# A change to a kernel

A Trainium2 kernel in Tile for eight cores. Each change is traced through the code before it is run; then its result is given, and at the end why.

## The inputs

From the reference program:

~~~python
kernel_name = 'mk_prb_d1_jaxref_r4_b561d4'
_drawn_inputs = setup_float32
def setup_float32(seed: int=0):
    np.random.seed(seed)
    _w = jnp.asarray
    def _L0_attn_setup():
        import jax, jax.numpy as jnp
        import numpy as np
        D_MODEL = 512
        NUM_HEADS = 16
        DK = D_MODEL // NUM_HEADS
        key = jax.random.key(0)
        kx, kq, kk, kv, ko = jax.random.split(key, 5)
        s = 1.0 / np.sqrt(D_MODEL)
        return {'x': jax.random.normal(kx, (4, 512, D_MODEL), dtype=jnp.float32), 'Wq': jax.random.normal(kq, (D_MODEL, D_MODEL), dtype=jnp.float32) * s, 'Wk': jax.random.normal(kk, (D_MODEL, D_MODEL), dtype=jnp.float32) * s, 'Wv': jax.random.normal(kv, (D_MODEL, D_MODEL), dtype=jnp.float32) * s, 'Wo': jax.random.normal(ko, (D_MODEL, D_MODEL), dtype=jnp.float32) * s}
    _L0_attn_in = _L0_attn_setup()
    def _L0_ffn_setup():
        import jax, jax.numpy as jnp
        import numpy as np
        B, S, H, I = (1, 64, 512, 1536)
        def _quantized_matmul(x, w, scale):
            wq = w.astype(jnp.float8_e4m3fn).astype(x.dtype)
            y = jnp.einsum('bsi,io->bso', x, wq)
            return y * scale
        key = jax.random.key(0)
        ks = jax.random.split(key, 7)
        return {'x': jax.random.normal(ks[0], (B, S, H), dtype=jnp.float32), 'gate_w': jax.random.normal(ks[1], (H, I), dtype=jnp.float32) * 0.02, 'up_w': jax.random.normal(ks[2], (H, I), dtype=jnp.float32) * 0.02, 'down_w': jax.random.normal(ks[3], (I, H), dtype=jnp.float32) * 0.02, 'gate_scale': jax.random.uniform(ks[4], (I,), dtype=jnp.float32, minval=0.5, maxval=1.5), 'up_scale': jax.random.uniform(ks[5], (I,), dtype=jnp.float32, minval=0.5, maxval=1.5), 'down_scale': jax.random.uniform(ks[6], (H,), dtype=jnp.float32, minval=0.5, maxval=1.5)}
    _L0_ffn_in = _L0_ffn_setup()
    _d = {'L0_attn_x': _L0_attn_in['x'], 'L0_attn_Wq': _L0_attn_in['Wq'], 'L0_attn_Wk': _L0_attn_in['Wk'], 'L0_attn_Wv': _L0_attn_in['Wv'], 'L0_attn_Wo': _L0_attn_in['Wo'], 'L0_ffn_gate_w': _L0_ffn_in['gate_w'], 'L0_ffn_up_w': _L0_ffn_in['up_w'], 'L0_ffn_down_w': _L0_ffn_in['down_w'], 'L0_ffn_gate_scale': _L0_ffn_in['gate_scale'], 'L0_ffn_up_scale': _L0_ffn_in['up_scale'], 'L0_ffn_down_scale': _L0_ffn_in['down_scale']}
    _x0 = _d['L0_attn_x']
    _d['L0_attn_x'] = jax.random.normal(jax.random.fold_in(jax.random.key(0), 1), (4, 1024, 512), dtype=_x0.dtype)
    del _x0
    return _d
def setup_float32(seed=0):
    import zlib
    import numpy as np
    out = dict(_drawn_inputs(seed))
    spreads = {}
    factors = {}
    for name, (base, spread) in spreads.items():
        noise = np.random.default_rng([zlib.crc32(name.encode()), seed]).standard_normal(out[name].shape)
        drawn = base * np.exp(spread * noise) if base else spread * noise
        out[name] = jnp.asarray(drawn.astype(out[name].dtype))
    for name, factor in factors.items():
        out[name] = (out[name] * factor).astype(out[name].dtype)
    return out
def setup_inputs():
    return {k: jnp.asarray(v).astype(jnp.bfloat16) for k, v in setup_float32(0).items()}
~~~

## The kernel

This version passes the check below.

~~~python
import contextlib
from concourse import mybir
import concourse.bass as bass
from concourse.masks import make_identity
from concourse.libnrt import PhysicalAddress, get_dma_mask_from_physical, logical_to_physical_core_id
BF = mybir.dt.bfloat16
F32 = mybir.dt.float32
I16 = mybir.dt.int16
I32 = mybir.dt.int32
AX = mybir.AxisListType
ALU = mybir.AluOpType
ACT = mybir.ActivationFunctionType
GROUPS = [list(range(8))]
def input_shard_spec():
    return {
        "L0_attn_x": (("core_a", "core_b"), None, None),
        "L0_attn_Wq": ("hbm", None),
        "L0_attn_Wk": ("hbm", None),
        "L0_attn_Wv": ("hbm", None),
        "L0_ffn_gate_w": (("core_a", "core_b"), "hbm"),
        "L0_ffn_up_w": (("core_a", "core_b"), "hbm"),
        "L0_ffn_down_w": (("core_a", "core_b"), "hbm"),
        "L0_ffn_gate_scale": ("hbm",),
        "L0_ffn_up_scale": ("hbm",),
        "L0_ffn_down_scale": ("hbm",),
    }
FULL = {0: [[(0, 0, 0, 512)], [(1, 128, 0, 384), (3, 384, 384, 128)]],
        1: [[(k, 0, 0, 512)] for k in range(5)] + [[(5, 128, 0, 384), (7, 384, 384, 128)]]}
def rounds_of(c):
    own = [[(g, *e) for e in rnd] for g in range(2) for rnd in FULL[c]]
    both = [[(g, 4 * c + 2, 256, 256 * g, 256) for g in range(2)]]
    at = len(own) if c == 0 else len(FULL[c])
    return own[:at] + both + own[at:]
def phys_of(arm, r):
    return logical_to_physical_core_id(arm.logical - arm.logical % 8 + r, arm.node_id_4, trn_type="TRN2")
def route(arm, src, dst):
    return get_dma_mask_from_physical(phys_of(arm, src), phys_of(arm, dst))
def ones_in(mask):
    return bin(mask).count("1")
def kernel(tc, ins, outs):
    with tc.manual_schedule(engines=None):
        kernel_body(tc, ins, outs)
def kernel_body(tc, ins, outs):
    nc = tc.nc
    x = ins["L0_attn_x"]
    out = outs[0]
    with contextlib.ExitStack() as st:
        sb = st.enter_context(tc.tile_pool(name="sb", bufs=1))
        work = st.enter_context(tc.tile_pool(name="work", bufs=3))
        ppool = st.enter_context(tc.tile_pool(name="pp", bufs=10))
        ps = st.enter_context(tc.tile_pool(name="ps", bufs=4, space=bass.MemoryType.PSUM))
        pss = st.enter_context(tc.tile_pool(name="pss", bufs=1, space=bass.MemoryType.PSUM))
        qpool = st.enter_context(tc.tile_pool(name="qpool", bufs=1))
        early_st = contextlib.ExitStack()
        early = early_st.enter_context(tc.tile_pool(name="early", bufs=1))
        x_sb = sb.tile([128, 8, 512], BF, name="x_sb")
        wnat = {n: early.tile([128, 2, 512], BF, name=n + "n") for n in ("Wq", "Wk", "Wv")}
        def loadx(eng, t, n):
            eng.dma_start(out=x_sb[:, t:t + n, :],
                          in_=x[0, 128 * t:128 * (t + n), :].rearrange("(t p) d -> p t d", p=128))
        def loadw(eng, n):
            eng.dma_start(out=wnat[n][:], in_=ins["L0_attn_" + n][:, :].rearrange("(t p) d -> p t d", p=128))
        loadx(nc.sync, 0, 1)
        loadx(nc.scalar, 1, 1)
        loadx(nc.sync, 2, 1)
        loadx(nc.scalar, 3, 1)
        loadw(nc.sync, "Wq")
        loadw(nc.scalar, "Wk")
        loadw(nc.sync, "Wv")
        gl = early.tile([128, 768], BF, name="gl")
        ul = early.tile([128, 768], BF, name="ul")
        dl = qpool.tile([128, 3, 256], BF, name="dl")
        gsb = early.tile([128, 768], BF, name="gsb")
        usb = early.tile([128, 768], BF, name="usb")
        dsb = qpool.tile([128, 256], BF, name="dsb")
        won = early.tile([128, 4, 2, 256], BF, name="won")
        wo_v = ins["L0_attn_Wo"][:, :].rearrange("(t p) d -> p t d", p=128)
        loadx(nc.sync, 4, 2)
        loadx(nc.scalar, 6, 2)
        nc.sync.dma_start(out=gl[:], in_=ins["L0_ffn_gate_w"][:, :])
        nc.sync.dma_start(out=gsb[:], in_=ins["L0_ffn_gate_scale"][:].partition_broadcast(128))
        nc.sync.dma_start(out=ul[:], in_=ins["L0_ffn_up_w"][:, :])
        nc.sync.dma_start(out=usb[:], in_=ins["L0_ffn_up_scale"][:].partition_broadcast(128))
        nc.sync.dma_start(out=dl[:], in_=ins["L0_ffn_down_w"][:, :].rearrange("(a p) d -> p a d", p=128))
        nc.sync.dma_start(out=dsb[:], in_=ins["L0_ffn_down_scale"][:].partition_broadcast(128))
        ident = sb.tile([128, 128], BF, name="ident")
        make_identity(nc, ident[:])
        mhalf = sb.tile([128, 1], F32, name="mhalf")
        nc.gpsimd.memset(mhalf[:], -0.5)
        warm = sb.tile([128, 1], F32, name="warm")
        nc.scalar.activation(out=warm[:], in_=mhalf[:], func=ACT.Exp)
        V = sb.tile([128, 8, 8, 33], BF, name="V")
        nc.gpsimd.memset(V[:, :, :, 32:33], 1.0)
        pid = nc.partition_id()
        h = pid % 2
        nc.sync.dma_start(out=won[:, :, 0, :], in_=wo_v[:, :, bass.ds(h * 256, 256)])
        nc.sync.dma_start(out=won[:, :, 1, :], in_=wo_v[:, :, bass.ds((1 - h) * 256, 256)])
        gq = sb.tile([128, 768], BF, name="gq")
        uq = sb.tile([128, 768], BF, name="uq")
        dq = sb.tile([128, 3, 256], BF, name="dq")
        gw = sb.tile([128, 8, 768], BF, name="gw")
        uw = sb.tile([128, 8, 768], BF, name="uw")
        dw = sb.tile([128, 8, 768], BF, name="dw")
        snd = [sb.tile([128, 256], BF, name=f"snd{j}") for j in range(4)]
        rcv = [sb.tile([128, 256], BF, name=f"rcv{j}") for j in range(4)]
        osb = [sb.tile([128, 512], BF, name=f"osb{j}") for j in range(4)]
        og = [sb.tile([128, 7, 512], BF, name=f"og{j}") for j in range(4)]
        shared = [t[:] for t in (gw, uw, dw, *rcv, *og)]
        cc = st.enter_context(tc.collective(replica_groups=GROUPS, shared_outs=shared, sems=16))
        def bcast(dst, src, k):
            cc.remote_dma_broadcast_einops(dst, src, remote_sem=cc.sems[k], repeat="R p f -> S p R f")
            cc.wait_inc(cc.sems[k], 16, acquire=[dst])
        def send(arm, dst_ap, src_ap, k, dst):
            me = arm.logical % 8
            pa = PhysicalAddress.from_phys(phys_of(arm, dst))
            cc.remote_dma(dst_ap, src_ap, remote_sem=cc.sems[k], pid=pa.pnc, routing_id=pa.rid,
                          dma_engine_mask=route(arm, me, dst))
        def evac(dst, src, eng):
            if eng == "v":
                nc.vector.tensor_copy(dst, src)
            else:
                nc.scalar.copy(dst, src)
        wT = {n: sb.tile([128, 4, 256], BF, name=n + "T") for n in wnat}
        WoT = sb.tile([128, 4, 512], BF, name="WoT")
        def transpose4(dst, src, eng):
            p = ps.tile([128, 4, 128], BF, name="tp", tag="ps")
            for k in range(4):
                nc.tensor.transpose(p[:, k, :], src[:, 128 * k:128 * k + 128], ident[:])
            evac(dst, p[:], eng)
        def transpose_w(n, o, eng):
            transpose4(wT[n][:, :, 128 * o:128 * o + 128], wnat[n][:, o, :], eng)
        def transpose_wo(o, eng):
            transpose4(WoT[:, :, 128 * o:128 * o + 128], won[:, o].rearrange("p s c -> p (s c)"), eng)
        xnT = sb.tile([128, 4, 1024], BF, name="xnT")
        xown = sb.tile([128, 4, 4, 128], BF, name="xown")
        mvs, rss, xns = {}, {}, {}
        s6s, ves = {}, {}
        def ln_stats(t):
            s6s[t] = work.tile([128, 6], F32, name="s6")
            nc.vector.bn_stats(s6s[t][:], x_sb[:, t, :])
        def ln_aggr(t):
            mvs[t] = work.tile([128, 2], F32, name="mv", bufs=4)
            nc.vector.bn_aggr(mvs[t][:], s6s[t][:])
        def ln_rstd(t):
            ve = work.tile([128, 1], F32, name="ve")
            nc.vector.tensor_scalar(ve[:], mvs[t][:, 1:2], 1e-5, None, op0=ALU.add)
            rss[t] = work.tile([128, 1], F32, name="rs", bufs=4)
            nc.gpsimd.tensor_tensor(rss[t][:], ve[:], mhalf[:], op=ALU.pow)
        def ln_norm(t):
            xns[t] = early.tile([128, 512], BF, name="xn", bufs=6)
            nc.vector.tensor_scalar(xns[t][:], x_sb[:, t, :], mvs[t][:, 0:1], rss[t][:], op0=ALU.subtract, op1=ALU.mult)
        def ln_t(t, eng):
            transpose4(xnT[:, :, 128 * t:128 * t + 128], xns[t][:], eng)
        QTT = sb.tile([128, 2048], BF, name="QTT")
        KTT = sb.tile([128, 2048], BF, name="KTT")
        QT = [QTT[:, 0:1024], QTT[:, 1024:2048]]
        KT = [KTT[:, 0:1024], KTT[:, 1024:2048]]
        def qk(n, dst, g, lo, w, eng):
            p = ps.tile([128, 512], F32, name="mm", tag="ps")
            for k in range(4):
                nc.tensor.matmul(p[:, 0:w], lhsT=wT[n][:, k, 128 * g:128 * g + 128], rhs=xnT[:, k, lo:lo + w],
                                 start=(k == 0), stop=(k == 3))
            evac(dst[g][:, lo:lo + w], p[:, 0:w], eng)
        def vproj(t, eng):
            p = ps.tile([128, 256], F32, name="mmv", tag="ps")
            for k in range(4):
                nc.tensor.matmul(p[:], lhsT=xnT[:, k, 128 * t:128 * t + 128], rhs=wT["Wv"][:, k, :],
                                 start=(k == 0), stop=(k == 3))
            evac(V[:, t, :, 0:32], p[:].rearrange("p (h d) -> p h d", h=8), eng)
        MAGIC = float(1.5 * 2.0 ** 20)
        qtmp = {}
        def quant_a(src, nm):
            e = qpool.tile([128, 768], I16, name="qe")
            nc.vector.tensor_scalar(e[:], src.bitcast(I16), 0x7F80, None, op0=ALU.bitwise_and)
            qtmp[nm] = e2 = qpool.tile([128, 768], BF, name="qe2", bufs=2)
            nc.vector.tensor_scalar(e2[:], e[:].bitcast(BF), 2.0 ** -6, MAGIC, op0=ALU.max, op1=ALU.mult)
        def quant_b(src, nm, eng):
            t = qpool.tile([128, 768], F32, name="qt")
            eng.tensor_tensor(t[:], src, qtmp[nm][:], op=ALU.add)
            qtmp[nm, "r"] = r = qpool.tile([128, 768], BF, name="qr")
            eng.tensor_tensor(r[:], t[:], qtmp[nm][:], op=ALU.subtract)
        def quant_c(dst, scale, nm):
            r = qtmp[nm, "r"]
            rv = r[:].rearrange("p (a c) -> p a c", a=3) if nm == "d" else r[:]
            nc.vector.tensor_tensor(dst, rv, scale, op=ALU.mult)
        Pt = {}
        def score_round(c, rnd):
            s = pss.tile([128, 4, 512], F32, name="sc")
            for (g, kt, qo, po, w) in rnd:
                for hh in range(4):
                    r = slice(32 * hh, 32 * hh + 32)
                    nc.tensor.matmul(s[:, hh, po:po + w], lhsT=KT[g][r, 128 * kt:128 * kt + 128],
                                     rhs=QT[g][r, 512 * c + qo:512 * c + qo + w], start=True, stop=True)
            pt = ppool.tile([128, 4, 512], BF, name="pt")
            nc.scalar.activation(out=pt[:], in_=s[:], func=ACT.Exp, scale=float(32 ** -0.5))
            for (g, kt, qo, po, w) in rnd:
                if kt >= 4 * c:
                    nc.gpsimd.affine_select(out=pt[:, :, po:po + 128], in_=pt[:, :, po:po + 128],
                                            pattern=[[0, 4], [1, 128]], compare_op=ALU.is_ge, fill=0.0,
                                            base=0, channel_multiplier=-1)
                Pt[g, c, kt] = (pt, po - qo)
        RC = sb.tile([128, 2, 8, 4, 1], F32, name="RC")
        an = sb.tile([128, 8, 2, 4, 32], BF, name="an")
        anf = an[:].rearrange("p t g h d -> p (t g h) d")
        def av(g, t0):
            c = t0 // 4
            p = ps.tile([128, 2, 4, 33], F32, name="av", tag="ps")
            for b in range(2):
                t = t0 + b
                for hh in range(4):
                    for kt in range(t + 1):
                        pt, d = Pt[g, c, kt]
                        q0 = 128 * (t - 4 * c) + d
                        nc.tensor.matmul(p[:, b, hh, :], lhsT=pt[:, hh, q0:q0 + 128], rhs=V[:, kt, 4 * g + hh, :],
                                         start=(kt == 0), stop=(kt == t))
            rc = RC[:, g, t0:t0 + 2]
            nc.vector.reciprocal(rc, p[:, :, :, 32:33])
            nc.vector.tensor_tensor(an[:, t0:t0 + 2, g], p[:, :, :, 0:32], rc.to_broadcast([128, 2, 4, 32]), op=ALU.mult)
        onec = sb.tile([128, 1], BF, name="onec")
        nc.gpsimd.memset(onec[:], 1.0)
        N_SUMS = 128 * 64
        def check_sums():
            rc = RC[:].rearrange("p g t h o -> p (g t h o)")
            lo = work.tile([128, 64], F32, name="lo")
            nc.vector.tensor_scalar(lo[:], rc, 1e-30, None, op0=ALU.is_ge)
            ok = work.tile([128, 64], BF, name="ok")
            nc.vector.scalar_tensor_tensor(ok[:], rc, 1e20, lo[:], op0=ALU.is_le, op1=ALU.mult)
            return ok
        def count_sums(ok):
            p = ps.tile([1, 64], F32, name="cnt", tag="ps")
            nc.tensor.matmul(p[:], lhsT=onec[:], rhs=ok[:], start=True, stop=True)
            cnt = work.tile([1, 1], I32, name="cnti")
            with nc.allow_low_precision("a count below 2**14"):
                nc.vector.tensor_reduce(cnt[:], p[:], axis=AX.X, op=ALU.add)
            return cnt
        def attention_true_max():
            sc = float(32 ** -0.5)
            ki = ppool.tile([128, 1024], I32, name="ki", tag="pt")
            nc.gpsimd.iota(ki[:], pattern=[[1, 1024]], base=0, channel_multiplier=-1)
            kp = ppool.tile([128, 1024], F32, name="kp", tag="pt")
            nc.vector.tensor_copy(kp[:], ki[:])
            with tc.For_i(0, 2, 1, hint_engines=()) as g:
                first = work.tile([128, 1], F32, name="first")
                nc.vector.memset(first[:], 0.0)
                with tc.For_i(0, 8, 1, hint_engines=()) as t:
                    pen = ppool.tile([128, 1024], F32, name="pen", tag="pt")
                    nc.vector.tensor_scalar(pen[:], kp[:], first[:], -3.0e38, op0=ALU.is_gt, op1=ALU.mult)
                    nc.vector.tensor_scalar(first[:], first[:], 128.0, None, op0=ALU.add)
                    for hh in range(4):
                        r = slice(32 * hh, 32 * hh + 32)
                        s = pss.tile([128, 4, 512], F32, name="sc")
                        sp = s[:, 0:2, :].rearrange("p a b -> p (a b)")
                        qkh = ppool.tile([32, 1152], BF, name="qkh", tag="pt")
                        nc.vector.tensor_copy(qkh[:, 0:128], QTT[r, bass.ds(g * 1024 + t * 128, 128)])
                        nc.vector.tensor_copy(qkh[:, 128:1152], KTT[r, bass.ds(g * 1024, 1024)])
                        for c in range(2):
                            nc.tensor.matmul(s[:, c, :], lhsT=qkh[:, 0:128], rhs=qkh[:, 128 + 512 * c:640 + 512 * c],
                                             start=True, stop=True)
                        sf = ppool.tile([128, 1024], F32, name="sf", tag="pt")
                        nc.vector.tensor_tensor(sf[:], sp, pen[:], op=ALU.add)
                        nb = work.tile([128, 1], F32, name="nb")
                        nc.vector.tensor_reduce(nb[:], sf[:], axis=AX.X, op=ALU.max)
                        nc.vector.tensor_scalar(nb[:], nb[:], -sc, None, op0=ALU.mult)
                        pr = ppool.tile([128, 1024], BF, name="pr", tag="pt")
                        nc.scalar.activation(out=pr[:], in_=sf[:], func=ACT.Exp, scale=sc, bias=nb[:])
                        tp = s[:, 2, :].bitcast(BF).rearrange("p (a b) -> p a b", a=8)
                        for kt in range(8):
                            nc.tensor.transpose(tp[:, kt, :], pr[:, 128 * kt:128 * kt + 128], ident[:])
                        prT = ppool.tile([128, 8, 128], BF, name="prT", tag="pt")
                        nc.vector.tensor_copy(prT[:], tp)
                        pa = s[:, 3, 0:33]
                        for kt in range(8):
                            nc.tensor.matmul(pa.unsqueeze(1), lhsT=prT[:, kt, :], rhs=V[:, kt, bass.ds(g * 4 + hh, 1), :],
                                             start=(kt == 0), stop=(kt == 7))
                        rc = work.tile([128, 1], F32, name="rc1")
                        nc.vector.reciprocal(rc[:], pa[:, 32:33])
                        nc.vector.tensor_scalar(anf[:, bass.ds(t * 8 + g * 4 + hh, 1), :], pa[:, 0:32].unsqueeze(1), rc[:], None,
                                                op0=ALU.mult)
        keep = {}
        def exchange(j):
            p = ps.tile([128, 2, 2, 128], BF, name="tpa", tag="ps")
            for b in range(2):
                for g in range(2):
                    nc.tensor.transpose(p[:, b, g, :], an[:, 2 * j + b, g].rearrange("p h d -> p (h d)"), ident[:])
            pv = p[:].rearrange("p b g q -> p b (g q)")
            keep[j] = late.tile([128, 256], BF, name=f"keep{j}")
            nc.vector.tensor_copy(snd[j][:].unsqueeze(1), pv[:, bass.ds(1 - h, 1), :])
            nc.vector.tensor_copy(keep[j][:].unsqueeze(1), pv[:, bass.ds(h, 1), :])
        def exchange_send(js):
            for arm in tc.SwitchCoreId([mybir.EngineType.Pool], n=256):
                me = arm.logical % 8
                for j in js:
                    send(arm, rcv[j][:], snd[j][:], 3 + j, me ^ 1)
                for j in js:
                    cc.wait_inc(cc.sems[3 + j], ones_in(route(arm, me ^ 1, me)), acquire=[rcv[j][:]])
        gwv = gw[:].rearrange("p (k s) c -> p k s c", k=4)
        uwv = uw[:].rearrange("p (k s) c -> p k s c", k=4)
        dwv = dw[:].rearrange("p (r s) (a c) -> p r a s c", r=4, a=3)
        xo = xown[:].rearrange("p k j t -> p k (j t)")
        hT = []
        pgs = {}
        def take_own(k):
            nc.vector.tensor_copy(xown[:, k].unsqueeze(2),
                                  xnT[:, k, :].rearrange("p (j s t) -> p j s t", j=4, s=2)[:, :, bass.ds(h, 1), :])
        def ffn_gate(m):
            hf, cc0 = m // 6, (m % 6) * 128
            pgs[m] = pg = ps.tile([128, 512], F32, name="mmg", tag="ps")
            for k in range(4):
                nc.tensor.matmul(pg[:], lhsT=gwv[:, k, hf, cc0:cc0 + 128], rhs=xo[:, k, :], start=(k == 0), stop=(k == 3))
            th = work.tile([128, 512], F32, name="th", bufs=2)
            nc.scalar.activation(out=th[:], in_=pg[:], func=ACT.Tanh, scale=0.5)
            sg = pgs[m] = work.tile([128, 512], F32, name="sg", bufs=2)
            nc.vector.scalar_tensor_tensor(sg[:], th[:], 1.0, pg[:], op0=ALU.add, op1=ALU.mult)
        held = []
        def ffn_up(m, hold=False):
            hf, cc0 = m // 6, (m % 6) * 128
            pu = ps.tile([128, 512], F32, name="mmu", tag="ps")
            for k in range(4):
                nc.tensor.matmul(pu[:], lhsT=uwv[:, k, hf, cc0:cc0 + 128], rhs=xo[:, k, :], start=(k == 0), stop=(k == 3))
            def rest():
                nc.vector.scalar_tensor_tensor(hT[m][:], pgs[m][:], 0.5, pu[:], op0=ALU.mult, op1=ALU.mult)
            held.append(rest) if hold else rest()
        def final(j, lo, w):
            p = ps.tile([128, 512], F32, name="mmo", tag="ps")
            pv = p[:, 0:w] if w < 512 else p[:].rearrange("p (s c) -> p s c", s=2)
            for m in range(12):
                rhs = dwv[:, m // 3, m % 3, lo // 256, lo % 256:lo % 256 + w] if w < 512 else dwv[:, m // 3, m % 3, :, :]
                nc.tensor.matmul(pv, lhsT=hT[m][:, 128 * j:128 * j + 128], rhs=rhs, start=(m == 0), stop=False)
            for k in range(4):
                src = keep[j] if k < 2 else rcv[j]
                nc.tensor.matmul(p[:, 0:w], lhsT=src[:, 128 * (k % 2):128 * (k % 2) + 128], rhs=WoT[:, k, lo:lo + w],
                                 start=False, stop=(k == 3))
            nc.vector.tensor_tensor(osb[j][:, lo:lo + w].unsqueeze(1), p[:, 0:w].unsqueeze(1),
                                    x_sb[:, bass.ds(2 * j + h, 1), lo:lo + w], op=ALU.add)
        def out_send(j, lo, w, k):
            ov = out[:, 256 * j:256 * j + 256, lo:lo + w].rearrange("b (s p) d -> p b s d", p=128)
            hi = lo + w
            for arm in tc.SwitchCoreId([mybir.EngineType.Pool, mybir.EngineType.SP, mybir.EngineType.Activation], n=256):
                me = arm.logical % 8
                if me:
                    send(arm, og[j][:, me - 1, lo:hi], osb[j][:, lo:hi], k, 0)
                else:
                    cc.wait_entry_barrier(synchronizes=[])
                    cc.wait_inc(cc.sems[k], sum(ones_in(route(arm, r, 0)) for r in range(1, 8)), acquire=[og[j][:, :, lo:hi]])
                    nc.sync.dma_start(out=out[0, 256 * j:256 * j + 128, lo:hi], in_=osb[j][:, lo:hi])
                    nc.sync.dma_start(out=ov[:, 1:4, 0, :], in_=og[j][:, 1:7:2, lo:hi])
                    nc.scalar.dma_start(out=ov[:, :, 1, :], in_=og[j][:, 0:7:2, lo:hi])
        warm_ps = pss.tile([128, 4, 512], F32, name="sc")
        wv_ = warm_ps[:].rearrange("p a b -> p (a b)").bitcast(BF)
        def spin(n):
            for i in range(n):
                nc.tensor.transpose(wv_[:, 128 * (i % 8):128 * (i % 8) + 128], ident[:], ident[:])
        spin(32)
        ln_stats(0)
        ln_stats(1)
        ln_aggr(0)
        ln_stats(2)
        ln_rstd(0)
        ln_aggr(1)
        ln_rstd(1)
        ln_stats(3)
        ln_norm(0)
        ln_aggr(2)
        ln_norm(1)
        ln_rstd(2)
        ln_aggr(3)
        ln_rstd(3)
        ln_norm(2)
        ln_norm(3)
        ln_stats(4)
        ln_stats(5)
        ln_aggr(4)
        ln_stats(6)
        ln_rstd(4)
        ln_aggr(5)
        ln_rstd(5)
        transpose_w("Wq", 0, "s")
        spin(8)
        transpose_w("Wk", 0, "s")
        spin(4)
        ln_t(0, "s")
        spin(4)
        ln_t(1, "s")
        spin(10)
        ln_t(2, "s")
        qk("Wq", QT, 0, 0, 256, "s")
        ln_t(3, "s")
        qk("Wk", KT, 0, 0, 256, "s")
        spin(4)
        qk("Wq", QT, 0, 256, 256, "s")
        qk("Wk", KT, 0, 256, 256, "s")
        ln_norm(4)
        ln_aggr(6)
        ln_stats(7)
        ln_rstd(6)
        ln_norm(5)
        ln_aggr(7)
        ln_rstd(7)
        ln_norm(6)
        quant_a(gl[:], "g")
        ln_norm(7)
        NPS, NP = 4, 10
        SEM = 0.12
        clk = {"pe": 10.3, "s": 10.5, "v": 13.7, "p": 12.9}
        slots = [0.0] * NPS
        slot_i = [0]
        psl = [0.0] * NP
        done = {("q", 0, 0): 10.5, ("k", 0, 0): 10.5, ("n", 4): 11.0, ("n", 5): 12.0, ("n", 6): 12.8, ("n", 7): 13.8, "ga": 13.5}
        INF = 1e9
        def dep(needs):
            return max([0.0] + [done.get(n, INF) for n in needs])
        class U:
            def __init__(self, name, fn, pe, ev, needs=(), after=0.0):
                self.name, self.fn, self.pe, self.ev, self.needs, self.after = name, fn, pe, ev, needs, after
            def start(self):
                return max(clk["pe"], dep(self.needs), slots[slot_i[0] % NPS], self.after)
            def emit(self):
                s0 = self.start()
                end = clk["pe"] = s0 + self.pe
                eng = min(self.ev, key=lambda e: max(clk[e], end + SEM) + self.ev[e])
                self.fn(eng)
                fin = clk[eng] = max(clk[eng], end + SEM) + self.ev[eng]
                slots[slot_i[0] % NPS] = fin + SEM
                slot_i[0] += 1
                done[self.name] = fin + SEM
        class Gate(U):
            def emit(self):
                s0 = self.start()
                end = clk["pe"] = s0 + self.pe
                self.fn("s")
                clk["s"] = max(clk["s"], end + SEM) + 0.48
                fin = clk["v"] = max(clk["v"], clk["s"] + SEM) + 0.6
                slots[slot_i[0] % NPS] = fin + SEM
                slot_i[0] += 1
                done[self.name] = end
                done[self.name + ("sg",)] = fin
        class Round:
            def __init__(self, c, rnd, i):
                self.c, self.rnd, self.i = c, rnd, i
                self.gs = {e[0] for e in rnd}
            def start(self):
                need = [(n, g, self.c) for n in "qk" for g in self.gs]
                return max(clk["pe"], dep(need), done.get("sc", 0.0), psl[self.i % NP])
            def emit(self):
                end = clk["pe"] = self.start() + 0.47
                score_round(self.c, self.rnd)
                fin = clk["s"] = max(clk["s"], end + SEM) + 1.76
                done["sc"] = fin + SEM
                psl[self.i % NP] = INF
                users[self.i % NP] = {(g, self.c) for g in self.gs}
                for (g, kt, qo, po, w) in self.rnd:
                    if kt >= 4 * self.c:
                        fin = clk["p"] = max(clk["p"], fin + SEM) + 0.58
                    done["p", g, self.c, kt] = fin + SEM
        users = {}
        class AV(U):
            def emit(self):
                U.emit(self)
                _, g, t0 = self.name
                if t0 % 4 == 2:
                    for i, left in users.items():
                        if (g, t0 // 4) in left:
                            left.discard((g, t0 // 4))
                            if not left:
                                psl[i] = clk["pe"] + SEM
        class B:
            def __init__(self, name, fn, eng, cost, needs=(), delay=0.0):
                self.name, self.fn, self.eng, self.cost, self.needs, self.delay = name, fn, eng, cost, needs, delay
            def start(self):
                return max(clk[self.eng], dep(self.needs))
            def emit(self):
                fin = clk[self.eng] = self.start() + self.cost
                self.fn()
                done[self.name] = fin + SEM + self.delay
        V512, V512F = {"v": 0.33, "s": 0.48}, {"v": 0.6, "s": 0.48}
        rounds = [Round(c, rnd, i) for i, (c, rnd) in enumerate((c, rnd) for c in range(2) for rnd in rounds_of(c))]
        qu = lambda n, dst, g, c: U((n[1], g, c), lambda e: qk(n, dst, g, 512 * c, 512, e), 1.05, V512F,
                                    [("x", t) for t in range(4 * c, 4 * c + 4)] + (["wq1", "wk1"] if g else []))
        for t in range(4):
            done["x", t] = 9.0
        lnt = lambda t: U(("x", t), lambda e: ln_t(t, e), 0.27, V512, [("n", t)])
        vp = lambda t: U(("v", t), lambda e: vproj(t, e), 0.54, {"v": 0.33, "s": 0.32}, ["wv0", "wv1", ("x", t)])
        avu = lambda g, t0: AV(("av", g, t0), lambda e: av(g, t0), 0.1 * (2 * t0 + 3) + 0.1, {"v": 0.65},
                               [("p", g, t0 // 4, kt) for kt in range(t0 + 2)] + [("v", kt) for kt in range(t0 + 2)])
        units = [U(f"w{n}1", lambda e, n=n: transpose_w("W" + n, 1, e), 0.27, V512) for n in "qk"]
        units += [qu("Wq", QT, 1, 0), qu("Wk", KT, 1, 0)]
        units += [lnt(t) for t in range(4, 8)]
        units += [U(f"wv{o}", lambda e, o=o: transpose_w("Wv", o, e), 0.27, V512, after=9.0) for o in range(2)]
        units += [qu("Wq", QT, 0, 1), qu("Wk", KT, 0, 1)]
        units += [vp(t) for t in range(4)]
        units += [qu("Wq", QT, 1, 1), qu("Wk", KT, 1, 1)]
        units += [avu(g, t0) for g in range(2) for t0 in (0, 2)]
        units += [vp(t) for t in range(4, 8)]
        units += [U(("wo", o), lambda e, o=o: transpose_wo(o, e), 0.27, V512, after=16.0) for o in range(4)]
        units += [avu(g, t0) for g in range(2) for t0 in (4, 6)]
        for m in range(12):
            units.append(Gate(("fg", m), lambda e, m=m: ffn_gate(m), 1.05, None, ["gw", "late", "xo"]))
            units.append(U(("fu", m), lambda e, m=m: ffn_up(m, hold[0]), 1.05, {"v": 0.6}, ["uw", ("fg", m), ("fg", m)]))
        dlf = dl[:].rearrange("p a c -> p (a c)")
        dqf = dq[:].rearrange("p a c -> p (a c)")
        dscale = dsb[:].unsqueeze(1).to_broadcast([128, 3, 256])
        bg = [B("gb", lambda: quant_b(gl[:], "g", nc.gpsimd), "p", 3.4, ["ga"]),
              B("ua", lambda: quant_a(ul[:], "u"), "v", 0.7),
              B("gc", lambda: (quant_c(gq[:], gsb[:], "g"), bcast(gw[:], gq[:], 0)), "v", 0.47, ["gb"]),
              B("ub", lambda: quant_b(ul[:], "u", nc.gpsimd), "p", 3.4, ["ua", "gc"]),
              B("uc", lambda: (quant_c(uq[:], usb[:], "u"), bcast(uw[:], uq[:], 1)), "v", 0.47, ["ub"]),
               B("xo", lambda: [take_own(k) for k in range(4)], "v", 0.8, [("x", t) for t in range(4, 8)]),
               B("da", lambda: quant_a(dlf, "d"), "v", 0.7, ["xo", "uc", ("fu", 3)]),
               B("db", lambda: quant_b(dlf, "d", nc.vector), "v", 1.9, ["da"]),
               B("dc", lambda: (quant_c(dq[:], dscale, "d"), bcast(dw[:], dqf, 2)), "v", 0.47, ["db"])]
        def open_late():
            nonlocal late
            early_st.close()
            late = st.enter_context(tc.tile_pool(name="late", bufs=1, reuse_waits="tile"))
            hT.extend(late.tile([128, 512], BF, name=f"hT{m}") for m in range(12))
        late = None
        bg.append(B("late", open_late, "p", 0.0, ["xo", "uc", "wv0", "wv1"] + [("wo", o) for o in range(4)]))
        bgs = [[b for b in bg if b.eng == "v"], [b for b in bg if b.eng == "p"]]
        def attention_left():
            return rounds or any(u.name[0] == "av" for u in units)
        hold = [False]
        def tail_steps():
            ok = check_sums()
            yield
            yield
            cnt = count_sums(ok)
            slot_i[0] += 1
            yield
            hold[0] = True
            yield
            hold[0] = False
            n_ok = nc.values_load(cnt[:], min_val=0, max_val=N_SUMS)
            with tc.If(n_ok < N_SUMS):
                attention_true_max()
            for j in range(4):
                exchange(j)
            exchange_send([0, 1, 2, 3])
            for fn in held:
                fn()
            yield
        steps = tail_steps()
        while rounds or units or any(bgs):
            if not attention_left():
                next(steps, None)
            if "gc" in done and "gw" not in done:
                done["gw"] = done["gc"] + 6.0
            if "uc" in done and "uw" not in done:
                done["uw"] = max(done["uc"] + 6.0, done["gw"] + 4.5)
            pick = None
            if rounds and rounds[0].start() <= clk["pe"] + 0.3:
                pick = rounds[0]
            else:
                cands = [u for u in units if u.start() < INF] + rounds[:1]
                cands = [u for u in cands if u.start() < INF]
                soon = [u for u in cands if u.start() <= clk["pe"] + 0.05]
                pick = soon[0] if soon else min(cands, key=lambda u: u.start(), default=None)
            t_pick = pick.start() if pick else INF
            ready = [b for b in bgs if b and b[0].start() < INF and b[0].start() <= t_pick + 0.8]
            if ready:
                ready[0].pop(0).emit()
                continue
            assert pick is not None
            (units if pick in units else rounds).remove(pick)
            pick.emit()
        for _ in steps:
            pass
        for k, (j, lo, w) in enumerate([(0, 0, 256), (0, 256, 256), (1, 0, 256), (1, 256, 256), (2, 0, 256), (2, 256, 256), (3, 0, 256),
                                        (3, 256, 128), (3, 384, 128)], 7):
            final(j, lo, w)
            out_send(j, lo, w, k)
~~~

## The check

Each version is built for the chip and then run in the instruction-level simulator with its race detector on. The run must end, and the outputs must be finite and agree with the reference within bounds. A version can fail by a data race, a semaphore race, a deadlock, NaN or inf, wrong values, a read of memory that it has not written, or a refusal by the build. The simulator fills memory that was never written with NaN and refuses most reads of bytes that still belong to an earlier tile. Tile gives a tile its slot at its first write; tiles of one tag take their slots in the order in which the code first writes them, while other ready work may be reordered; a deadlock over slots is found when the kernel is built.

## Change 1, to the kernel above

~~~diff
--- before.py
+++ after.py
@@ -75,8 +75,8 @@
         dsb = qpool.tile([128, 256], BF, name="dsb")
         won = early.tile([128, 4, 2, 256], BF, name="won")
         wo_v = ins["L0_attn_Wo"][:, :].rearrange("(t p) d -> p t d", p=128)
-        loadx(nc.sync, 4, 2)
-        loadx(nc.scalar, 6, 2)
+        loadx(nc.scalar, 4, 2)
+        loadx(nc.sync, 6, 2)
         nc.sync.dma_start(out=gl[:], in_=ins["L0_ffn_gate_w"][:, :])
         nc.sync.dma_start(out=gsb[:], in_=ins["L0_ffn_gate_scale"][:].partition_broadcast(128))
         nc.sync.dma_start(out=ul[:], in_=ins["L0_ffn_up_w"][:, :])
@@ -106,7 +106,7 @@
         osb = [sb.tile([128, 512], BF, name=f"osb{j}") for j in range(4)]
         og = [sb.tile([128, 7, 512], BF, name=f"og{j}") for j in range(4)]
         shared = [t[:] for t in (gw, uw, dw, *rcv, *og)]
-        cc = st.enter_context(tc.collective(replica_groups=GROUPS, shared_outs=shared, sems=16))
+        cc = st.enter_context(tc.collective(replica_groups=GROUPS, shared_outs=shared, sems=15))
         def bcast(dst, src, k):
             cc.remote_dma_broadcast_einops(dst, src, remote_sem=cc.sems[k], repeat="R p f -> S p R f")
             cc.wait_inc(cc.sems[k], 16, acquire=[dst])
@@ -367,13 +367,6 @@
         ln_rstd(3)
         ln_norm(2)
         ln_norm(3)
-        ln_stats(4)
-        ln_stats(5)
-        ln_aggr(4)
-        ln_stats(6)
-        ln_rstd(4)
-        ln_aggr(5)
-        ln_rstd(5)
         transpose_w("Wq", 0, "s")
         spin(8)
         transpose_w("Wk", 0, "s")
@@ -381,31 +374,22 @@
         ln_t(0, "s")
         spin(4)
         ln_t(1, "s")
-        spin(10)
+        spin(4)
         ln_t(2, "s")
         qk("Wq", QT, 0, 0, 256, "s")
-        ln_t(3, "s")
+        ln_t(3, "v")
         qk("Wk", KT, 0, 0, 256, "s")
-        spin(4)
+        transpose_w("Wv", 0, "v")
+        transpose_w("Wv", 1, "v")
         qk("Wq", QT, 0, 256, 256, "s")
         qk("Wk", KT, 0, 256, 256, "s")
-        ln_norm(4)
-        ln_aggr(6)
-        ln_stats(7)
-        ln_rstd(6)
-        ln_norm(5)
-        ln_aggr(7)
-        ln_rstd(7)
-        ln_norm(6)
-        quant_a(gl[:], "g")
-        ln_norm(7)
         NPS, NP = 4, 10
         SEM = 0.12
-        clk = {"pe": 10.3, "s": 10.5, "v": 13.7, "p": 12.9}
+        clk = {"pe": 10.0, "s": 10.1, "v": 9.2, "p": 7.4}
         slots = [0.0] * NPS
         slot_i = [0]
         psl = [0.0] * NP
-        done = {("q", 0, 0): 10.5, ("k", 0, 0): 10.5, ("n", 4): 11.0, ("n", 5): 12.0, ("n", 6): 12.8, ("n", 7): 13.8, "ga": 13.5}
+        done = {("q", 0, 0): 10.2, ("k", 0, 0): 10.2, "wv0": 8.9, "wv1": 9.3}
         INF = 1e9
         def dep(needs):
             return max([0.0] + [done.get(n, INF) for n in needs])
@@ -484,10 +468,9 @@
                                [("p", g, t0 // 4, kt) for kt in range(t0 + 2)] + [("v", kt) for kt in range(t0 + 2)])
         units = [U(f"w{n}1", lambda e, n=n: transpose_w("W" + n, 1, e), 0.27, V512) for n in "qk"]
         units += [qu("Wq", QT, 1, 0), qu("Wk", KT, 1, 0)]
+        units += [vp(t) for t in range(4)]
         units += [lnt(t) for t in range(4, 8)]
-        units += [U(f"wv{o}", lambda e, o=o: transpose_w("Wv", o, e), 0.27, V512, after=9.0) for o in range(2)]
         units += [qu("Wq", QT, 0, 1), qu("Wk", KT, 0, 1)]
-        units += [vp(t) for t in range(4)]
         units += [qu("Wq", QT, 1, 1), qu("Wk", KT, 1, 1)]
         units += [avu(g, t0) for g in range(2) for t0 in (0, 2)]
         units += [vp(t) for t in range(4, 8)]
@@ -499,7 +482,15 @@
         dlf = dl[:].rearrange("p a c -> p (a c)")
         dqf = dq[:].rearrange("p a c -> p (a c)")
         dscale = dsb[:].unsqueeze(1).to_broadcast([128, 3, 256])
-        bg = [B("gb", lambda: quant_b(gl[:], "g", nc.gpsimd), "p", 3.4, ["ga"]),
+        def stats(t):
+            ln_stats(t)
+            ln_aggr(t)
+            ln_rstd(t)
+        st_ = lambda t: B(("st", t), lambda: stats(t), "v", 0.8, delay=0.75)
+        nm_ = lambda t: B(("n", t), lambda: ln_norm(t), "v", 0.33, [("st", t)])
+        bg = [st_(4), st_(5), nm_(4), st_(6), nm_(5), st_(7), nm_(6), nm_(7),
+              B("ga", lambda: quant_a(gl[:], "g"), "v", 0.7),
+              B("gb", lambda: quant_b(gl[:], "g", nc.gpsimd), "p", 3.4, ["ga"]),
               B("ua", lambda: quant_a(ul[:], "u"), "v", 0.7),
               B("gc", lambda: (quant_c(gq[:], gsb[:], "g"), bcast(gw[:], gq[:], 0)), "v", 0.47, ["gb"]),
               B("ub", lambda: quant_b(ul[:], "u", nc.gpsimd), "p", 3.4, ["ua", "gc"]),
@@ -565,6 +556,6 @@
         for _ in steps:
             pass
         for k, (j, lo, w) in enumerate([(0, 0, 256), (0, 256, 256), (1, 0, 256), (1, 256, 256), (2, 0, 256), (2, 256, 256), (3, 0, 256),
-                                        (3, 256, 128), (3, 384, 128)], 7):
+                                        (3, 256, 256)], 7):
             final(j, lo, w)
             out_send(j, lo, w, k)
~~~

### Trace

1. Hunks, in order.
 - `loadx` for tiles 4-5 moves to the ACT queue, and 6-7 to the SP queue. Both write `x_sb`.
 - `sems=16` becomes 15.
 - The early block of `ln_stats`/`ln_aggr`/`ln_rstd` for t = 4..6 goes. It touches tags `s6`, `mv`, `ve`, `rs`.
 - `spin(10)` becomes `spin(4)`, `ln_t(3)` evacuates on VectorE, and the later `spin(4)` is replaced by two `transpose_w("Wv", ...)`, which touch tag `ps` and `wT["Wv"]`.
 - The early `ln_norm(4..7)`, the last statistics and `quant_a(gl[:], "g")` go.
 - `clk` and `done` get new starting values.
 - The Wv units are removed and `vp(0..3)` moves ahead of `lnt(4..7)`.
 - `bg` gains `st_`, `nm_` and "ga".
 - The last two 128-column output pieces become `(3, 256, 256)`.

2. Semaphores: does any index reach 15? `bcast` uses k = 0, 1, 2. `exchange_send` uses `3 + j`, so 3..6. The final list now holds (0,0), (0,256), (1,0), (1,256), (2,0), (2,256), (3,0), (3,256): eight pieces from 7, so 7..14. Fifteen semaphores give indices 0..14. Each k has one waiting place, so removing the old ninth piece takes its send and its wait away together.

3. The merged piece: does it cover the columns and fit? In `final(3, 256, 256)`, `w < 512`, so `pv = p[:, 0:256]` and the right operand is `dwv[:, m // 3, m % 3, 1, 0:256]`. `WoT[:, k, 256:512]` and `osb[3][:, 256:512]` agree. The accumulation starts at m = 0 and stops at k = 3 over the same 256 columns. In `out_send`, `hi = 512`; senders write `og[3][:, me - 1, 256:512]`, and core 0 waits for the sum of the seven routes' engine counts before the two DMAs that read `og`. Columns 0..511 of j = 3 are covered once.

4. Loads: `x_sb` tiles 4-5 come by `nc.scalar`, 6-7 by `nc.sync`. The Trainium skill's DMA page says that completion is not ordered by the issuing queue, so a reader has to wait on the transfer itself. No line relies on the queue's order, and the two DMAs write disjoint tile columns.

5. Early transposes of Wv: who writes the source? `loadw(nc.sync, "Wv")` precedes. Four transposes fill `p[:, k, :]` of a [128, 4, 128] bf16 tile (1 KiB, one bank), and VectorE copies 2-byte data out of PSUM, a legal read. `wT["Wv"][:, :, 0:128]` then `[128:256]` are both written before any `vproj`. With `done["wv0"]` and `done["wv1"]` preset, `vp` and `late` find their needs. No remaining unit writes these names, so nothing is missing or doubled.

6. `ln_t(3, "v")`: could VectorE stand in front of something PE needs? The order on VectorE is norms 0..3, the copy of `ln_t(3)`, the two Wv copies, then the loop. Each copy depends on transposes earlier in PE's order. In tag `ps`, the tiles from Wq0 to the last `qk` each have their reader emitted right after the writer, so the four slots turn over. `qk("Wq", QT, 0, 256, 256)` reads `xnT[:, k, 256:512]`, written by `ln_t(2)` and `ln_t(3)`, both emitted.

7. The spins write only `warm_ps` through `wv_`. The last is before `ln_t(2)`, and the first `score_round` takes the single `sc` slot afterwards. Nothing reads `warm_ps`, so fewer spins remove no producer.

8. The new background list, by hand. `bgs` splits by engine: VectorE has st4, st5, n4, st6, n5, st7, n6, n7, ga, ua, gc, uc, xo, da, db, dc; Pool has gb, ub, late. st4 starts at 9.2, ends at 10.0 and records `done` 10.87; st5 ends at 10.8; n4 starts at 10.87. Does a name go unrecorded? `("n", t)` is what `lnt` needs, `"ga"` is what "gb" needs, and both are set by `B.emit`. `lnt(4)` is at INF until n4 is emitted and is filtered from `cands`; with no pick, `t_pick = INF` lets the next `bg` through. The assertion therefore needs an empty or blocked pair of lists, and the head of the VectorE list has no needs. `st_` does not overwrite `st`, which `open_late` uses.

9. Slots of the LayerNorm tiles. `mv` and `rs` have four: t = 4 replaces t = 0, whose last reader `ln_norm(0)` is already emitted, and likewise up to t = 7 replacing t = 3. `s6` and `ve` have three, each read at once. `xn` has six: n4 and n5 take fresh slots, n6 needs `ln_t(0)` and n7 needs `ln_t(1)`, both emitted. No slot waits on later code.

10. Pool order: `ln_rstd(4..7)` uses `nc.gpsimd`. Could it sit behind a `bcast` wait? The `st_` entries precede "gc" in one list popped from its head, so all four are issued before the first `wait_inc`. Every core emits the same order, and each send precedes its own wait.

11. Does `early` close too soon? "late" needs xo, uc, wv0, wv1 and the four wo. `xo` needs x4..x7, so all `xn` readers are emitted; `uc` implies the reads of `gl`, `gsb`, `ul`, `usb`. The Wq and Wk second halves are the first units, ready from the start, while wo waits for `after=16.0`. The closing comes after its readers.

12. P slots: 5 rounds for c = 0 and 13 for c = 1, 18 over ten slots. Rounds 10..14 need the c = 0 `av` units, whose V tiles now come earlier. Rounds 15..17 reuse 5..7, freed by `av(0, 6)`, whose P tiles lie in rounds 5..11. `av(g, 0)` needs a subset of `av(g, 2)` and stands before it in the list, so freeing on the second is sound.

13. The tail: retiming may change which unit runs while `hold[0]` is true. At most one emission falls there. If it is an up projection, one `ps` slot stays held through the four `exchange` tiles. Three others remain, each exchange tile is copied out at once, and slots come from a free pool, so the fourth exchange takes a released slot; were slots strictly rotated, the fourth would wait on `rest`, emitted later. If a gate lands there, nothing is held. `keep[j] = late.tile(...)` needs "late" open: 18 rounds at about 2.5 µs end past 40 on the model clock, while uc and wo are done well before.

14. Weighing: no data or semaphore fault is found, and every moved read has its writer ahead. The riskiest new access is `vproj` and `late` relying on preset `wv0`/`wv1`; `transpose_w("Wv", 1, "v")`, emitted before the loop, closes it. The remaining doubt is slot order around the held projection, a possible deadlock only. The forecast is a pass.

Verdict before the run: it passes the check (chance of passing: 88 in 100).

### Result

The version deadlocked.

~~~text
concourse.bass_interp.DeadlockException: Deadlock detected!
Tile sg_791 (needed by I-792, InstTensorScalarPtr from kernel.py::313) is waiting for a slot of tag 'sg' (without tag= or offset=, a tile's tag is its name) of pool 'work' (bufs=2); all of that tag's slots are held by sg_766, sg_782.
Tile mmg_832 (needed by I-833, InstMatmult from kernel.py::309) is waiting for a slot of tag 'ps' of pool 'ps' (bufs=4); all of that tag's slots are held by mmg_784, mmu_801, mmu_807, mmu_826.
If the tiles on a line above must be live at the same time, raise bufs= for their tag or give some of them another tag.
Core 0, ins I-806, InstTensorScalarPtr from kernel.py::321 deadlocked waiting for instruction I-792, InstTensorScalarPtr from kernel.py::313 to start in instruction I-806
Core 0, ins I-812, InstTensorScalarPtr from kernel.py::321 deadlocked waiting for instruction I-806, InstTensorScalarPtr from kernel.py::321 to start in instruction I-812
Core 0, ins I-831, InstTensorScalarPtr from kernel.py::321 deadlocked waiting for instruction I-792, InstTensorScalarPtr from kernel.py::313 to complete in instruction I-831
Core 0, ins I-831, InstTensorScalarPtr from kernel.py::321 deadlocked waiting for instruction I-812, InstTensorScalarPtr from kernel.py::321 to start in instruction I-831
Core 0, ins I-834, InstMatmult from kernel.py::309 deadlocked waiting for instruction I-833, InstMatmult from kernel.py::309 to start in instruction I-834
Core 0, ins I-835, InstMatmult from kernel.py::309 deadlocked waiting for instruction I-834, InstMatmult from kernel.py::309 to start in instruction I-835
Core 0, ins I-838, InstActivation from kernel.py::311 deadlocked waiting for instruction I-836, InstMatmult from kernel.py::309 to complete in instruction I-838
Core 0, ins I-840, InstTensorScalarPtr from kernel.py::313 deadlocked waiting for instruction I-838, InstActivation from kernel.py::311 to complete in instruction I-840
[cut]
~~~

## Trying a fix

Tag `sg` has two slots, freed only by the `rest` of `ffn_up`. A gate takes nine ids: tile, four matmuls, `th`, activation, `sg`, write. So `mmg_784` leads to `sg_791` and I-792; an up projection takes six, so `mmu_801` ends in I-806, `mmu_807` in I-812. Three gates thus precede the first up projection's reader: I-792 waits for a slot, and I-806 stands behind it on VectorE. The full `ps` line follows from that. A gate needs only "gw", "late", "xo", while "uw" comes at least 4.5 after "gw"; the model does not count `sg` slots. The new clocks and unit order likely left PE free in that gap. With `bufs=2`, gate m must come after up projection m - 2. `th` is read within its gate.

~~~diff
--- before.py
+++ after.py
@@ -478,5 +478,6 @@
         units += [avu(g, t0) for g in range(2) for t0 in (4, 6)]
         for m in range(12):
-            units.append(Gate(("fg", m), lambda e, m=m: ffn_gate(m), 1.05, None, ["gw", "late", "xo"]))
+            units.append(Gate(("fg", m), lambda e, m=m: ffn_gate(m), 1.05, None,
+                              ["gw", "late", "xo"] + ([("fu", m - 2)] if m > 1 else [])))
             units.append(U(("fu", m), lambda e, m=m: ffn_up(m, hold[0]), 1.05, {"v": 0.6}, ["uw", ("fg", m), ("fg", m)]))
         dlf = dl[:].rearrange("p a c -> p (a c)")
~~~

A third gate stays at INF until up projection 0 is emitted, so at most two `sg` tiles lack an emitted reader. "late" already needs "uc", which sets "uw", so the added need forms no cycle and the assertion should hold. A held `rest` is emitted before the next unit. No tile or byte is added. The emission order shifts again, and a fault behind the deadlock, in the tail or among the P slots, could still show. A pass is likely. Chance of passing: 87 in 100.

The patched version passed the check.

The run confirms that keeping a third gate behind up projection 0 ends the deadlock, and that the check finds no fault in the tail or among the P slots on the paths that it ran; the patched version was not run on a chip. The patch cures the fault for the check and keeps every line of the change's intent. It gives up only the freedom to emit gate m before up projection m - 2. That the new clocks and unit order opened the gap was tested by no run alone.

## Why change 1 failed

The rule is in the code: with `bufs=2`, a third `sg` tile needs the first one's reader, and under `tc.manual_schedule(engines=None)`, where each engine issues its instructions in the order written, that reader must not stand behind it on VectorE. The passing kernel gave its gates and up projections the same needs lists. Only the emission order from its clocks, unit list and background list kept its gates within two slots.

On a chip. The build stops while the instructions are being ordered, so no program exists and nothing reaches a chip.

The trace in hindsight. Step 9 counted slots only for LayerNorm tiles and skipped `sg`, a `work` tag whose last reader sits in a different unit. Step 13 then said "If a gate lands there, nothing is held", which is true only of `ps`: a gate holds an `sg` slot until its up's `rest()`. Step 14 put the remaining doubt at the held projection, which is the wrong place. No held projection stands here: after mmu_801 come four matmuls and then I-806 at once.

What was assumed is that the new clocks and unit order keep each gate near its up. The needs lists give no such guarantee, and `dep` never mentions `sg`. Carrying the loop by hand past "late" would have shown three gates ahead of the first of their ups, though not back to back: ids 768 to 774 lie between the first two.

Step 10 also erred in its premise: `wait_inc` by default executes nothing and holds no engine, so nothing could sit behind it on Pool; its conclusion stands.

To carry over. When a change retimes a greedy emission model, list every tag whose writer and last reader lie in different units, and check that the needs lists, or else the emission order worked out by hand for these clocks, keep the number outstanding within `bufs`; here the model tracked `ps` but not `sg`.
